# Layer-0 turn-back of aggregated rows fused with the layer-1 query scores: one matmul per tile against an identity widened by the query weights, with new PSUM placement and evacuation copies

A Trainium2 kernel in raw Bass, reviewed for correctness before it was run.

## The reference

~~~python
import numpy as np
import jax
import jax.numpy as jnp
def _softmax(x, axis=-1):
    return jax.nn.softmax(x, axis=axis)
def _gelu(x):
    return jax.nn.gelu(x, approximate=True)
def _silu(x):
    return jax.nn.silu(x)
def _sigmoid(x):
    return jax.nn.sigmoid(x)
def _layernorm(x, axis=-1, eps=1e-05):
    m = jnp.mean(x, axis=axis, keepdims=True)
    v = jnp.var(x, axis=axis, keepdims=True)
    return (x - m) / jnp.sqrt(v + eps)
def _scatter_add(tgt, idx, src, axis=0):
    return tgt.at[idx].add(src)
def _segment_sum(src, seg, n):
    return jax.ops.segment_sum(src, seg, n)
kernel_name = 'mk_gnn_resnorm_d2_gnn_r64_2f5480'
def setup_inputs(seed: int=0):
    np.random.seed(seed)
    _w = jnp.asarray
    def _rec_inputs():
        import jax
        import jax.numpy as jnp
        _gk = jax.random.key(seed)
        x = -0.0008691 + 1 * jax.random.normal(jax.random.fold_in(_gk, 1), (50000, 128), jnp.float32)
        src = jax.random.randint(jax.random.fold_in(_gk, 2), (12500,), 0, 50000, jnp.int32)
        dst = jax.random.randint(jax.random.fold_in(_gk, 3), (12500,), 0, 50000, jnp.int32)
        _o = jnp.argsort(dst, stable=True)
        src = src[_o]
        dst = dst[_o]
        edge_attr_128 = -8.513e-05 + 0.999844 * jax.random.normal(jax.random.fold_in(_gk, 12), (12500, 128), jnp.float32)
        edge_type_8 = jax.random.randint(jax.random.fold_in(_gk, 14), (12500,), 0, 8, jnp.int32)
        return (x, src, dst, edge_attr_128, edge_type_8)
    x, src, dst, edge_attr_128, edge_type_8 = _rec_inputs()
    def _L0_gnn_setup():
        import jax, jax.numpy as jnp
        import numpy as np
        N_NODES = 10000
        N_EDGES = 10000
        D = 128
        key = jax.random.key(seed)
        ks = jax.random.split(key, 10)
        sc = 1.0 / np.sqrt(D)
        return {'node_features': jax.random.normal(ks[0], (N_NODES, D), jnp.float32), 'edge_features': jax.random.normal(ks[1], (N_EDGES, D), jnp.float32), 'src': jax.random.randint(ks[2], (N_EDGES,), 0, N_NODES), 'dst': jax.random.randint(ks[3], (N_EDGES,), 0, N_NODES), 'W_node': jax.random.normal(ks[4], (D, D), jnp.float32) * sc, 'b_node': jnp.zeros((D,), jnp.float32), 'W_edge': jax.random.normal(ks[5], (D, D), jnp.float32) * sc, 'b_edge': jnp.zeros((D,), jnp.float32), 'W_msg': jax.random.normal(ks[6], (D, D), jnp.float32) * sc, 'b_msg': jnp.zeros((D,), jnp.float32)}
    _L0_gnn_all = _L0_gnn_setup()
    _L0_gnn_in = {k: v for k, v in _L0_gnn_all.items() if k in ('W_node', 'b_node', 'W_edge', 'b_edge', 'W_msg', 'b_msg')}
    del _L0_gnn_all
    def _L1_gnn_setup():
        import jax, jax.numpy as jnp
        import numpy as np
        N_NODES = 50000
        N_EDGES = 500000
        F_DIM = 128
        N_REL = 8
        N_LAYERS = 2
        NEG_SLOPE = 0.2
        def _segment_softmax(logits, seg, num_segments):
            m = jax.ops.segment_max(logits, seg, num_segments=num_segments)
            m = jax.lax.stop_gradient(m)
            e = jnp.exp(logits - m[seg])
            denom = jax.ops.segment_sum(e, seg, num_segments=num_segments)
            return e / (denom[seg] + 1e-16)
        def _rgat_layer(h, src, dst, edge_type, W, q, k, b):
            n = h.shape[0]
            xw = jnp.einsum('nf,rfg->rng', h, W)
            out_j = xw[edge_type, src]
            out_i = xw[edge_type, dst]
            logits = jax.nn.leaky_relu((out_i @ q + out_j @ k)[:, 0], NEG_SLOPE)
            alpha = _segment_softmax(logits, dst, n)
            agg = jax.ops.segment_sum(alpha[:, None] * out_j, dst, num_segments=n)
            return agg + b
        key = jax.random.key(seed)
        ks = jax.random.split(key, 6)
        x = jax.random.normal(ks[0], (N_NODES, F_DIM), dtype=jnp.float32)
        edge_index = jax.random.randint(ks[1], (2, N_EDGES), 0, N_NODES)
        edge_type = jax.random.randint(ks[2], (N_EDGES,), 0, N_REL)
        W = jax.random.normal(ks[3], (N_LAYERS, N_REL, F_DIM, F_DIM), dtype=jnp.float32) * (1.0 / np.sqrt(F_DIM)).astype(np.float32)
        att_q = jax.random.normal(ks[4], (N_LAYERS, F_DIM, 1), dtype=jnp.float32) * 0.1
        att_k = jax.random.normal(ks[5], (N_LAYERS, F_DIM, 1), dtype=jnp.float32) * 0.1
        bias = jnp.zeros((N_LAYERS, F_DIM), dtype=jnp.float32)
        return {'x': x, 'W': W, 'att_q': att_q, 'att_k': att_k, 'bias': bias, 'edge_index': edge_index, 'edge_type': edge_type}
    _L1_gnn_all = _L1_gnn_setup()
    _L1_gnn_in = {k: v for k, v in _L1_gnn_all.items() if k in ('W', 'att_q', 'att_k', 'bias')}
    del _L1_gnn_all
    return {'x': x, 'src': src, 'dst': dst, 'edge_attr_128': edge_attr_128, 'edge_type_8': edge_type_8, 'L0_gnn_W_node': _L0_gnn_in['W_node'], 'L0_gnn_b_node': _L0_gnn_in['b_node'], 'L0_gnn_W_edge': _L0_gnn_in['W_edge'], 'L0_gnn_b_edge': _L0_gnn_in['b_edge'], 'L0_gnn_W_msg': _L0_gnn_in['W_msg'], 'L0_gnn_b_msg': _L0_gnn_in['b_msg'], 'L1_gnn_W': _L1_gnn_in['W'], 'L1_gnn_att_q': _L1_gnn_in['att_q'], 'L1_gnn_att_k': _L1_gnn_in['att_k'], 'L1_gnn_bias': _L1_gnn_in['bias']}
def reference(x, src, dst, edge_attr_128, edge_type_8, L0_gnn_W_node, L0_gnn_b_node, L0_gnn_W_edge, L0_gnn_b_edge, L0_gnn_W_msg, L0_gnn_b_msg, L1_gnn_W, L1_gnn_att_q, L1_gnn_att_k, L1_gnn_bias):
    import jax
    import jax.numpy as jnp
    def _L0_gnn_ref(node_features, edge_features, src, dst, W_node, b_node, W_edge, b_edge, W_msg, b_msg):
        import jax, jax.numpy as jnp
        import numpy as np
        N_NODES = 10000
        N_EDGES = 10000
        D = 128
        h = node_features @ W_node.T + b_node
        e = edge_features @ W_edge.T + b_edge
        msg = h[src] + e
        msg = msg @ W_msg.T + b_msg
        n = node_features.shape[0]
        s = jax.ops.segment_sum(msg, dst, num_segments=n)
        deg = jax.ops.segment_sum(jnp.ones(dst.shape, msg.dtype), dst, num_segments=n)
        return s / jnp.maximum(deg, 1.0)[:, None]
    def _L1_gnn_ref(x, W, att_q, att_k, bias, edge_index, edge_type):
        import jax, jax.numpy as jnp
        import numpy as np
        N_NODES = 50000
        N_EDGES = 500000
        F_DIM = 128
        N_REL = 8
        N_LAYERS = 2
        NEG_SLOPE = 0.2
        def _segment_softmax(logits, seg, num_segments):
            m = jax.ops.segment_max(logits, seg, num_segments=num_segments)
            m = jax.lax.stop_gradient(m)
            e = jnp.exp(logits - m[seg])
            denom = jax.ops.segment_sum(e, seg, num_segments=num_segments)
            return e / (denom[seg] + 1e-16)
        def _rgat_layer(h, src, dst, edge_type, W, q, k, b):
            n = h.shape[0]
            xw = jnp.einsum('nf,rfg->rng', h, W)
            out_j = xw[edge_type, src]
            out_i = xw[edge_type, dst]
            logits = jax.nn.leaky_relu((out_i @ q + out_j @ k)[:, 0], NEG_SLOPE)
            alpha = _segment_softmax(logits, dst, n)
            agg = jax.ops.segment_sum(alpha[:, None] * out_j, dst, num_segments=n)
            return agg + b
        src, dst = (edge_index[0], edge_index[1])
        h = x
        for l in range(W.shape[0]):
            h = _rgat_layer(h, src, dst, edge_type, W[l], att_q[l], att_k[l], bias[l])
            h = jax.nn.relu(h)
        return h
    edge_index = jnp.stack([src, dst])
    x = _layernorm(x + _L0_gnn_ref(x, edge_attr_128, src, dst, L0_gnn_W_node, L0_gnn_b_node, L0_gnn_W_edge, L0_gnn_b_edge, L0_gnn_W_msg, L0_gnn_b_msg), axis=-1)
    x = _layernorm(x + _L1_gnn_ref(x, L1_gnn_W, L1_gnn_att_q, L1_gnn_att_k, L1_gnn_bias, edge_index, edge_type_8), axis=-1)
    return x
_drawn_inputs = setup_inputs
def setup_inputs(seed=0):
    import zlib
    import numpy as np
    out = dict(_drawn_inputs(seed))
    spreads = {'L0_gnn_b_node': (0.0, 0.293),
     'L0_gnn_b_edge': (0.0, 0.289),
     'L0_gnn_b_msg': (0.0, 0.268),
     'L1_gnn_bias': (0.0, 0.1)}
    factors = {'L1_gnn_att_q': 51.166, 'L1_gnn_att_k': 45.233}
    for name, (base, spread) in spreads.items():
        noise = np.random.default_rng([zlib.crc32(name.encode()), seed]).standard_normal(out[name].shape)
        drawn = base * np.exp(spread * noise) if base else spread * noise
        out[name] = jnp.asarray(drawn.astype(out[name].dtype))
    for name, factor in factors.items():
        out[name] = (out[name] * factor).astype(out[name].dtype)
    return out
~~~

## The kernel before

This version passed the check below.

Parts that the change does not touch are left out, as marked.

~~~python
from contextlib import ExitStack
import concourse.bass as bass
from concourse import mybir
ALU = mybir.AluOpType
ACT = mybir.ActivationFunctionType
AX = mybir.AxisListType
F32 = mybir.dt.float32
BF16 = mybir.dt.bfloat16
I32 = mybir.dt.int32
U8 = mybir.dt.uint8
P = 128
EPS = 1e-5
SLOPE = 0.2
BIG = 1.0e30
SKIP = 1.0e6
G = 7
class Tally:
    def __init__(self, eng, sem):
        self.eng, self.sem, self.n = eng, sem, 0
    def of(self, ins):
        ins.then_inc(self.sem, 1)
        self.n += 1
        return ins
    def wait(self, n=None):
        self.eng.wait_ge(self.sem, self.n if n is None else n)
    def step(self, ins):
        self.of(ins)
        self.wait()
def graph_layers(nc, x, src, dst, ea, typ, w_node, b_node, w_edge, b_edge, w_msg, b_msg, w_rel, att_q,
                 att_k, bias, out):
    N, D = x.shape
    E = src.shape[0]
    R = w_rel.shape[1]
    TL = -(-E // P)
    NG = TL // G
    EP = P * TL
    QF, LAST = E // P, E % P
    GD = G * D
    HALVES = ((0, 512), (512, GD))
    SL = TL
    SC = SL // 2
    assert SL == 2 * SC
    FULL, REST = E // SL, E % SL
    assert D == P and TL % G == 0 and NG % 2 == 0 and QF == TL - 1 and 0 < LAST < P
    assert FULL == P - 1 and 0 < REST < SL
    BR = 10
    BC = N // P // BR
    BREM = N - BC * BR * P
    assert BREM <= P and (N // P) % BR == 0
    SLOTS = 3
    K_A = 3
    K_H = [K_A + NG, K_A + NG + 1 + 13]
    K_M = [K_H[0] + 1, K_H[1] + 2]
    K_E = [K_H[1], BC + 1]
    END = NG * (R - 1)
    TURN = [0] + [5 * g - 1 - max(0, g - NG + 3) for g in range(1, NG)]
    HA = 8
    N0 = (TURN[HA - 1] + 4, TURN[NG - 1] + 4)
    PIECES = 8
    STORE = [n + 2 * (PIECES - 1) for n in N0]
    SUMS = [STORE[0] + 5 + 4 * g for g in range(HA)]
    for g in range(HA, NG):
        SUMS.append(max(SUMS[-1] + 4, STORE[1] + 5, (g + 1) * (R - 1) + (4 if g < NG - 1 else 2)))
    SPARE = HA - 1
    SPREAD = [max(STORE[g >= HA], (g + 1) * (R - 1)) for g in range(NG - 1)]
    SPREAD.append(max(STORE[1], SUMS[SPARE]) + 1)
    REFILLS = [g for g in range(NG) if g != SPARE] + [SPARE]
    SLOTS_ALL = SUMS[-1] + 10
    CARRIES = ("keys", "turn", "turn", "max", None, "sum", "whole", None)
    GS = G + G % 2
    W = 2 * BR + 2 * GS
    XD, XS = 2 * BR, 2 * BR + GS
    assert BR % 2 == 0
    assert 0 < K_E[1] - K_M[1] < NG and SUMS[HA] > STORE[1] + 2
    x1_table = nc.dram_tensor("x1_table", (EP, D), F32).ap()
    h1_table = nc.dram_tensor("h1_table", (EP, D), F32).ap()
    typ_rows = nc.dram_tensor("typ_rows", (TL, P), U8).ap()
    same_rows = nc.dram_tensor("same_rows", (TL, P), U8).ap()
    alpha_rows = nc.dram_tensor("alpha_rows", (TL, P), F32).ap()
    with ExitStack() as ctx:
        def sb(name, shape, dt=F32):
            return ctx.enter_context(nc.sbuf_tensor(name, shape, dt))
        def sem(name):
            return ctx.enter_context(nc.semaphore(name))
        xs = sb("xs", [P, TL, D])
        ys = sb("ys", [P, TL, D])
        xd = sb("xd", [P, TL, D])
        work = sb("work", [P, 2, GD])
        stage = sb("stage", [P, SLOTS * BR * D])
        opT = sb("opT", [P, 2, GD])
        typB = sb("typB", [P, 2, GD], U8)
        sameB = sb("sameB", [P, 2, GD], U8)
        wr = sb("wr", [P, R, D])
        q8c = sb("q8c", [P, TL, R])
        q8r = sb("q8r", [TL, R, P])
        mixed = sb("mixed", [P, 2, P])
        identS = sb("identS", [P, P + 2])
        carryF = sb("carryF", [TL, TL])
        carryB = sb("carryB", [TL, TL])
        relu_row = sb("relu_row", [P, 2, P])
        turn = sb("turn", [P, P + 1])
        far = sb("far", [1, TL])
        hotE = sb("hot_edges", [P, TL, R], U8)
        wqk = sb("wqk", [P, 2, 2 * R])
        qk = sb("qk", [P, 2, 2])
        bcol = sb("bcol", [P, 8])
        first = sb("first", [P, 2])
        tail = sb("tail", [P, 1])
        skip = sb("skip", [P, 1])
        keep = sb("keep", [TL, 2])
        epsc = sb("epsc", [P, 1])
        srcI = sb("srcI", [P, TL], I32)
        dstG = sb("dstG", [P, TL], I32)
        outI = sb("outI", [P, TL], I32)
        posI = sb("posI", [P, TL], I32)
        src1 = sb("src1", [P, TL])
        rcpC = sb("rcpC", [P, TL])
        same, nxt, pre, suf, gate, rcp, qR, t0, keyed = (sb("r_" + n, [TL, P]) for n in
                                                          ("same", "next", "pre", "suf", "gate", "rcp", "q", "t0", "keyed"))
        lg_a, fm_a, mx_a = (sb("r_" + n, [P, P]) for n in ("lg", "fm", "m"))
        colbf = sb("colbf", [P, 2, 2, SC + 1], BF16)
        st = sb("st", [P, 2, W, 3])
        sd = sb("sd", [P, 2, W])
        rs = sb("rs", [P, 2, W])
        nm = sb("nm", [P, 2, W])
        ps_y = ctx.enter_context(nc.psum_tensor("ps_y", [P, 2, 1024], F32))
        ps_t = ctx.enter_context(nc.psum_tensor("ps_t", [P, 1024], F32))
        ps_k = ctx.enter_context(nc.psum_tensor("ps_k", [P, 512], F32))
        ps_s = ctx.enter_context(nc.psum_tensor("ps_s", [P, 512], F32))
        ident = identS[:, 1:P + 1]
        m_node, m_edge = mixed[:, 0, :], mixed[:, 1, :]
        hot = mixed[0:TL].rearrange("p a b -> p (a b)").bitcast(U8).rearrange("p (r e) -> p r e", e=P)
        lg, fm, mx = (a[0:TL, :] for a in (lg_a, fm_a, mx_a))
        lgC, fmC, mxC = (a[:, 0:TL] for a in (lg_a, fm_a, mx_a))
        k8c = opT[:, 1, 0:TL * R].rearrange("p (t r) -> p t r", r=R)
        kcol = opT[:, 1, TL * R:TL * R + TL]
        S0 = 6 * G
        def scr(n, width=1):
            return xd[:, S0 + n:S0 + n + width, :].rearrange("p a b -> p (a b)")
        srcR, typR, dstR, prevR, nextR = (scr(n)[0:TL, :].bitcast(I32) for n in range(5))
        dstS, aboveS, diffS, lowS = (scr(5 + n)[:, 0:SL].bitcast(I32) for n in range(4))
        srcF, dstF, outF = (scr(9 + n)[0:TL, :] for n in range(3))
        w_sm = scr(12, 3).rearrange("p (a b) -> p a b", a=3)
        w_mT = scr(15)
        diags = scr(16, 2)[0:TL, 0:2 * TL]
        spread = scr(18, 2)[0:TL, :]
        typ8, same8 = (scr(21 + n)[0:TL, 0:P // 4].bitcast(U8) for n in range(2))
        ones = scr(55)
        wT = xd[:, S0 + 23:S0 + 23 + 2 * R, :]
        w_all = xd[:, S0 + 23 + 2 * R:S0 + 23 + 4 * R, :]
        srcB = work[:, 0, :].bitcast(I32)
        stepT = work[:, 1, :].bitcast(BF16).rearrange("p (u e) -> p u e", u=2)
        hits = wr[:, 0:4, :].rearrange("p a b -> p (a b)").bitcast(BF16)[:, 0:G * SC].rearrange("p (t c) -> p t c", c=SC)
        def slot(c):
            b = c % SLOTS
            return stage[:, b * BR * D:(b + 1) * BR * D].rearrange("p (r d) -> p r d", d=D)
        def grp(t, g):
            return t[:, g * G:g * G + G, :]
        def cols_of(t, g):
            return grp(t, g).rearrange("p a b -> p (a b)")
        def grpc(t, g):
            return t[:, g * G:g * G + G]
        def masked(n):
            return work[:, n % 3, :] if n % 3 < 2 else opT[:, 0, :]
        def alpha_home(g):
            return cols_of(xs, SPARE if g == NG - 1 else g)
        def back(t):
            return ps_s[:, t * P:(t + 1) * P] if t < 4 else ps_k[:, (t - 4) * P:(t - 3) * P]
        def wide(ap, n):
            return ap.unsqueeze(2).to_broadcast([ap.shape[0], ap.shape[1], n])
        def mid(ap, n):
            return ap.unsqueeze(1).to_broadcast([ap.shape[0], n, ap.shape[1]])
        src_in = sem("src_in"); idx_in = sem("idx_in"); par_in = sem("par_in"); w0_in = sem("w0_in"); w1_in = sem("w1_in")
        ea_in = [sem(f"ea_in{c}") for c in range(NG // 2)]
        flags_out = sem("flags_out"); srcB_in = sem("srcB_in")
        typB_in = [sem(f"typB_in{u}") for u in range(2)]
        sameB_in = [sem(f"sameB_in{u}") for u in range(2)]
        bulk_in = [sem(f"bulk_in{b}") for b in range(SLOTS)]
        bulk_out = [sem(f"bulk_out{b}") for b in range(SLOTS)]
        xs_in = [[sem(f"xs_in{j}{u}") for u in range(2)] for j in range(3)]
        xd_in = [sem(f"xd_in{u}") for u in range(2)]
        tab_out = [[sem(f"tab_out{j}{u}") for u in range(2)] for j in range(2)]
        rows_out = sem("rows_out")
        skips = sem("skips"); consts = sem("consts"); fills = sem("fills")
        src_f = sem("src_f"); src_T = sem("src_T"); src_r = sem("src_r"); flags_f = sem("flags_f")
        dst_f = sem("dst_f"); dst_T = sem("dst_T"); dst_r = sem("dst_r")
# ... lines 187 to 196 left out
        f_sum = sem("f_sum"); f_sd = sem("f_sd"); f_rs = sem("f_rs")
        f_rows = [sem(f"f_rows{j}") for j in range(3)]
        f_q = [sem(f"f_q{j}") for j in range(2)]; f_qs = [sem(f"f_qs{j}") for j in range(2)]
        q_T = sem("q_T"); q_used = sem("q_used")
        cy_in = sem("cy_in"); cy_ps = sem("cy_ps")
# ... lines 202 to 222 left out
        BLOCKS = ((0, Q16), (Q16, QF))
        WHOLE = ((0, 112), (112, FULL))
        N_IDX = 4 + 3 + 3 + 3 + 3 + 2
        N_PAR = 15
        block = ctx.enter_context(nc.Block())
        @block.sync
        def _(sp):
# ... lines 230 to 233 left out
            def src_spread(g):
                if (g + 1) * GD <= E:
                    sp.dma_start(srcB, src_pad[:, g * GD:(g + 1) * GD].to_broadcast([P, GD])).then_inc(srcB_in, 16)
                    return
                real = E - g * GD
                sp.dma_start(srcB[:, 0:real], src_pad[:, g * GD:E].to_broadcast([P, real])).then_inc(srcB_in, 16)
                sp.dma_start(srcB[:, real:GD], src_pad[:, 0:GD - real].to_broadcast([P, GD - real])).then_inc(srcB_in, 16)
            def same_spread(n):
                g = n % NG
                sp.dma_start(sameB[:, n % 2, :], same_flat[:, g * GD:(g + 1) * GD].to_broadcast([P, GD])).then_inc(sameB_in[n % 2], 16)
            def typ_spread(n):
                g = n % NG
                sp.dma_start(typB[:, n % 2, :], typ_flat[:, g * GD:(g + 1) * GD].to_broadcast([P, GD])).then_inc(typB_in[n % 2], 16)
            def edges(c):
                t0_, t1_ = 2 * c * G, min(2 * (c + 1) * G, QF)
                sp.dma_start(ys[:, t0_:t1_, :], ea[t0_ * P:t1_ * P].rearrange("(t p) d -> p t d", p=P)).then_inc(ea_in[c], 16)
                if t1_ == QF:
                    sp.dma_start(ys[0:LAST, QF, :], ea[QF * P:E]).then_inc(ea_in[c], 16)
                    sp.dma_start(ys[LAST:P, QF, :], ea[0:P - LAST]).then_inc(ea_in[c], 16)
            def bulk_step(k):
                b = (k - 1) % SLOTS
# ... lines 255 to 300 left out
            for g in range(NG + 1):
# ... lines 302 to 309 left out
                if g:
                    sp.wait_ge(f_rows[0], g)
                    sp.dma_start(grp(x1_rows, g - 1), grp(xd, g - 1)).then_inc(tab_out[0][(g - 1) % 2], 16)
                    bulk_step(K_A + g - 1)
                if g == NG - 1:
                    sp.wait_ge(p_ready, 1)
                    sp.dma_start(wr[:], w_rel[0].rearrange("r f g -> f r g")).then_inc(w0_in, 16)
            def alpha_store(j, half):
                sp.wait_ge(s_alpha[j], half + 1)
                if half:
                    for g in range(HA):
                        sp.wait_ge(al_in[g], 16 * (j + 1))
                    sp.dma_start(alpha_rows, lg).then_inc(al_out, 16)
                else:
                    sp.dma_start(alpha_rows[0:HA * G, :], lg[0:HA * G, :]).then_inc(al_out, 16)
                sp.wait_ge(al_out, 16 * (2 * j + half + 1))
            def alpha_spread(j, g):
                if g < NG - 1:
                    sp.wait_ge(m_used[j], (g + 1) * (R - 1))
                else:
                    sp.wait_ge(g_mul[j], SPARE + 1)
                sp.dma_start(alpha_home(g), alpha_flat[:, g * GD:(g + 1) * GD].to_broadcast([P, GD])).then_inc(al_in[g], 16)
            def sums_step(j, g):
                sp.wait_ge(g_scan[j], g + 1)
# ... lines 334 to 336 left out
            def h1_store(g):
                sp.wait_ge(f_rows[1], g + 1)
                sp.dma_start(grp(h1_rows, g), grp(ys, g)).then_inc(tab_out[1][g % 2], 16)
            for j in range(2):
                for k in range(K_H[j], K_M[j] - 1):
# ... lines 342 to 364 left out
                        sp.wait_ge(m_used[0], END)
                        sp.dma_start(wr[:], w_rel[1].rearrange("r f g -> f r g")).then_inc(w1_in, 16)
        @block.gpsimd
        def _(pool):
            nc.gpsimd.memset(dstR, N).then_inc(fills, 1)
            nc.gpsimd.memset(prevR, -1).then_inc(fills, 1)
            nc.gpsimd.memset(nextR, -1).then_inc(fills, 1)
            nc.gpsimd.memset(dstS, N).then_inc(fills, 1)
            nc.gpsimd.memset(aboveS, -1).then_inc(fills, 1)
            nc.gpsimd.memset(ones, 1.0).then_inc(consts, 1)
            nc.gpsimd.memset(epsc[:], EPS).then_inc(consts, 1)
            nc.gpsimd.memset(identS[:], 0.0).then_inc(consts, 1)
            nc.gpsimd.memset(turn[:], 0.0).then_inc(consts, 1)
            nc.gpsimd.memset(skip[:], 0.0).then_inc(consts, 1)
            pool.wait_ge(consts, 5)
            nc.gpsimd.affine_select(out=skip[:], in_=skip[:], compare_op=ALU.is_ge, fill=-BIG,
                                    base=HA * G - 1, pattern=[[0, 1]], channel_multiplier=-1).then_inc(skips, 1)
            nc.gpsimd.affine_select(out=identS[:], in_=identS[:], compare_op=ALU.not_equal, fill=1.0, base=1,
                                    pattern=[[-1, P + 2]], channel_multiplier=1).then_inc(consts, 1)
            def gather(g, buf, table, idx, sems, bound=None, first=None):
                u = g % 2
                if g >= 2:
                    pool.wait_ge(sems[u], 16 * G * (g // 2))
                for t in range(g * G, g * G + G):
                    if first is not None:
                        behind(g, first + t - g * G)
                    extra = {} if bound is None else dict(bounds_check=bound, oob_is_err=False)
                    nc.gpsimd.indirect_dma_start(
                        out=buf[:, t, :], out_offset=None, in_=table,
                        in_offset=bass.IndirectOffsetOnAxis(ap=idx[:, t:t + 1], axis=0), **extra).then_inc(sems[u], 16)
            def behind(g, n):
                i = g - 2
                if g == 0:
                    if n == G:
                        pool.wait_ge(mix_p, 1)
                    elif n == G + 1:
                        pool.wait_ge(cy_ps, 1)
# ... lines 402 to 412 left out
                elif i < 1:
                    return
                elif n == 0:
                    pool.wait_ge(a_T, 3 * i + 2)
# ... lines 417 to 443 left out
            for j in range(2):
# ... lines 445 to 447 left out
                for g in range(NG):
                    pool.wait_ge((a_norm, refill)[j], g + 1 if j == 0 else REFILLS.index(g) + 1)
                    gather(g, xs, (x1_table, h1_table)[j], posI, xs_in[j + 1], EP - 1)
            for b in range(SLOTS):
                pool.wait_ge(bulk_out[b], 16 * len(range(b, BC + 1, SLOTS)))
            for g in range(NG):
                pool.wait_ge(f_rows[2], g + 1)
                for t in range(g * G, g * G + G):
                    if g == NG - 1:
                        pool.wait_ge(f_rows[2], t - g * G + NG)
                    nc.gpsimd.indirect_dma_start(
                        out=out, out_offset=bass.IndirectOffsetOnAxis(ap=outI[:, t:t + 1], axis=0),
# ... lines 460 to 462 left out
        def _(pe):
            identQ = ident[0:TL, 0:TL]
            pe.wait_ge(consts, 6)
            pe.wait_ge(src_f, 1)
            pe.transpose(ps_s[:, 0:TL], srcF, identQ).then_inc(src_T, 1)
            pe.wait_ge(dst_f, 1)
            pe.transpose(ps_t[:, 512:512 + TL], dstF, identQ)
            pe.transpose(ps_t[:, 512 + P:512 + P + TL], outF, identQ).then_inc(dst_T, 1)
            pe.wait_ge(diag_r, 1)
            pe.matmul(ps_k[0:TL, P:P + 2 * TL], ones[0:TL, 0:TL], diags, start=True, stop=True).then_inc(diag_p, 1)
            pe.wait_ge(par_in, 16 * N_PAR)
            pe.transpose(ps_t[:, 0:P], w_sm[:, 0, :], ident).then_inc(wmT_p, 1)
            for a in range(2 * R):
                mm = pe.transpose(ps_y[:, a // R, a % R * P:(a % R + 1) * P], w_all[:, a, :], ident)
            mm.then_inc(wrT_p, 1)
            pe.wait_ge(wmT_s, 1)
            pe.matmul(ps_t[:, P:2 * P], w_sm[:, 1, :], w_mT, start=True, stop=True)
            pe.matmul(ps_t[:, 2 * P:3 * P], w_sm[:, 2, :], w_mT, start=True, stop=True)
            pe.wait_ge(bsum_r, 1)
            pe.matmul(ps_t[:, 3 * P:3 * P + 1], w_mT, bcol[:, 2:3], start=True, stop=True).then_inc(mix_p, 1)
            uses = [0]
            def carry_product(mat, rhs, n):
                uses[0] += 1
                pe.wait_ge(cy_in, uses[0])
                pe.matmul(ps_s[0:TL, 0:n], mat[:], rhs, start=True, stop=True).then_inc(cy_ps, 1)
            def carry_turn():
                uses[0] += 1
                pe.wait_ge(cy_in, uses[0])
                pe.transpose(ps_s[:, 0:P], turn[:, 0:P], ident).then_inc(cy_ps, 1)
            carry_product(carryF, t0[:, P - 1:P], 1)
            pe.wait_ge(deg_r, 1)
# ... lines 494 to 496 left out
            def turn_group(buf, g):
                pe.wait_ge(a_Ts, turned[0])
                for t in range(g * G, g * G + G):
                    mm = pe.transpose(ps_t[:, (t - g * G) * P:(t - g * G + 1) * P], buf[:, t, :], ident)
                mm.then_inc(a_T, 1)
                turned[0] += 1
            def query_scores(j, g, ready, n):
                pe.wait_ge(ready, n)
                if g:
                    pe.wait_ge(f_qs[j], g)
                for t in range(G):
                    mm = pe.matmul(ps_k[:, 3 * P + t * R:3 * P + (t + 1) * R], ys[:, g * G + t, :], wqk[:, 0, j * R:(j + 1) * R],
                                   start=True, stop=True)
                mm.then_inc(f_q[j], 1)
            def positions(g):
                pe.wait_ge(p_step, g + 1)
                for t in range(G):
                    o = ps_y[:, 1, t * P:t * P + SC + 1]
                    for u in range(2):
                        for w in range(2):
                            mm = pe.matmul(o, stepT[:, u, t * P:(t + 1) * P], colbf[:, w, u, :],
                                           start=(u == w == 0), stop=(u == w == 1))
                mm.then_inc(p_row, 1)
            def turn_xs(g):
                pe.wait_ge(xs_in[0][g % 2], (g // 2 + 1) * (16 * G))
                turn_group(xs, g)
            def messages(g):
                if g % 2 == 0:
                    pe.wait_ge(ea_in[g // 2], 16 if g < NG - 2 else 48)
                turn_group(ys, g)
                pe.wait_ge(a_Ts, turned[0])
                if g:
                    pe.wait_ge(a_ys, g)
                for lo, hi in HALVES:
                    pe.matmul(ps_y[:, 0, lo:hi], m_node, opT[:, 0, lo:hi], start=True, stop=False)
                    mm = pe.matmul(ps_y[:, 0, lo:hi], m_edge, opT[:, 1, lo:hi], start=False, stop=True)
                mm.then_inc(a_msg, 1)
            for a in range(2 * R):
                mm = pe.matmul(ps_k[:, 2 * a:2 * a + 2], wT[:, a, :], qk[:, a // R, :], start=True, stop=True)
            mm.then_inc(wqk_p, 1)
            def rows_scores(g):
                pe.wait_ge(f_rows[0], g + 1)
                turn_group(xd, g)
                pe.wait_ge(x_used, min(g + 2, NG))
# ... lines 541 to 548 left out
            for g in range(NG):
# ... lines 550 to 553 left out
                if g >= 2:
                    pe.wait_ge(f_qs[0], g - 1)
                pe.wait_ge(a_scan, g + 1)
                for t in range(G):
                    mm = pe.transpose(back(t), ys[:, g * G + t, :], ident)
                mm.then_inc(x_T, 1)
                if g < NG - 1:
                    messages(g + 1)
# ... lines 562 to 570 left out
            def ps_t_free(*until):
                for s_, n in held[0]:
                    pe.wait_ge(s_, n)
                held[0] = until
            def layer(j):
                def turn_rows(g):
                    pe.wait_ge(xs_in[j + 1][g % 2], (g // 2 + 1) * (16 * G))
                    ps_t_free((m_Ts[j], g + 1))
                    for t in range(G):
                        mm = pe.transpose(ps_t[:, t * P:(t + 1) * P], xs[:, g * G + t, :], ident)
                    mm.then_inc(m_T[j], 1)
                def back_rows(g):
                    pe.wait_ge(g_act[j], g + 1)
                    if j == 0:
                        ps_t_free((f_rows[1], g + 1), (f_qs[1], g + 1))
                    else:
                        ps_t_free((last_used, g + 1))
                    for t in range(G):
                        mm = pe.transpose(ps_t[:, t * P:(t + 1) * P], ys[:, g * G + t, :], ident)
                    if j == 0:
                        for t in range(G):
                            mm = pe.matmul(ps_t[:, GD + t * R:GD + (t + 1) * R], ys[:, g * G + t, :], wqk[:, 0, R:2 * R],
                                           start=True, stop=True)
                    mm.then_inc(g_T[j], 1)
                def carry(p):
                    kind = CARRIES[p]
                    if kind == "keys":
                        uses[0] += 1
                        pe.wait_ge(cy_in, uses[0])
                        pe.transpose(ps_s[0:TL, 0:P], kcol, ident).then_inc(cy_ps, 1)
                    elif kind == "turn":
                        carry_turn()
                    elif kind == "max":
                        carry_product(carryB, mx[:, 0:1], 1)
                    elif kind == "sum":
                        carry_product(carryF, fm[:, P - 1:P], 1)
                    elif kind == "whole":
                        carry_product(carryB, rcp[:, 0:1], 1)
                def key_scores(g):
                    pe.wait_ge(m_Ts[j], g + 1)
                    if g:
                        pe.wait_ge(k_c[j], g)
                    for t in range(G):
                        mm = pe.matmul(ps_k[:, t * R:(t + 1) * R], xs[:, g * G + t, :], wqk[:, 1, j * R:(j + 1) * R],
                                       start=True, stop=True)
                    mm.then_inc(k_s[j], 1)
                def product(g, r, n):
                    u = g % 2
                    if r:
                        pe.wait_ge(m_mask[j], n + 1)
                    for lo, hi in HALVES:
                        rows = masked(n)[:, lo:hi] if r else cols_of(xs, g)[:, lo:hi]
                        mm = pe.matmul(ps_y[:, u, lo:hi], wr[:, r, :], rows, start=(r == 0), stop=(r == R - 1))
                    if r:
                        mm.then_inc(m_used[j], 1)
                pe.wait_ge(f_qs[j], NG)
                for r in range(R):
                    mm = pe.transpose(ps_y[0:TL, 1, r * P:(r + 1) * P], q8c[:, :, r], ident)
                mm.then_inc(q_T, 1)
                turn_rows(0)
                pe.wait_ge(w_diff, j + 1)
                for n in range(SLOTS_ALL):
# ... lines 633 to 653 left out
                    if n == STORE[1] + 1:
                        uses[0] += 1
                        pe.wait_ge(cy_in, uses[0])
                        pe.matmul(ps_s[:, 0:1], ident[0:TL, HA * G - 1:HA * G].to_broadcast([TL, P]), keep[:, 1:2],
                                  start=True, stop=True).then_inc(cy_ps, 1)
            for j in range(2):
                layer(j)
        @block.scalar
        def _(act):
            a = nc.scalar
            def copy(o, i_):
                return a.activation(o, i_, ACT.Copy)
            def out_of_psum(o, i_, producer, n, done):
                act.wait_ge(producer, n)
                copy(o, i_).then_inc(done, 1)
            act.dma_start(w_sm[:, 0, :], w_msg).then_inc(par_in, 16)
            act.dma_start(w_sm[:, 1, :], w_node).then_inc(par_in, 16)
# ... lines 671 to 680 left out
            act.wait_ge(wmT_p, 1)
            copy(w_mT, ps_t[:, 0:P]).then_inc(wmT_s, 1)
            act.wait_ge(wrT_p, 1)
            copy(wT[:, 0:R, :], ps_y[:, 0, :].rearrange("p (a b) -> p a b", b=P))
            copy(wT[:, R:2 * R, :], ps_y[:, 1, :].rearrange("p (a b) -> p a b", b=P)).then_inc(wrT_s, 1)
            act.wait_ge(mix_p, 1)
            copy(m_node, ps_t[:, P:2 * P]).then_inc(mix_s, 1)
            copy(m_edge, ps_t[:, 2 * P:3 * P]).then_inc(mix_s, 1)
            def root(k, lo, hi):
                h = k % 2
                return a.activation(sd[:, h, lo:hi], st[:, h, lo:hi, 2], ACT.Sqrt, bias=epsc[:, 0:1], scale=1.0 / D)
            def bulk_norm(k, half, rows=range(BR)):
                h, c, done = k % 2, k - half, (b_norm1, b_norm2)[half]
                for r in rows:
                    n = half * BR + r
                    ins = a.activation(slot(c)[:, r, :], slot(c)[:, r, :], ACT.Identity,
                                       bias=nm[:, h, n:n + 1], scale=rs[:, h, n:n + 1])
                if rows[-1] == BR - 1:
                    ins.then_inc(done, 1)
            def bulk_step(k, first=True, second=True):
                act.wait_ge(b_sum, k + 1)
                root(k, 0 if first else BR, 2 * BR if second else BR).then_inc(b_sd, 1)
                act.wait_ge(b_rs, k + 1)
                if first:
                    bulk_norm(k, 0)
                if second:
                    bulk_norm(k, 1)
            def norm_rows(buf, g, h, o, done, each=False):
                for t in range(G):
                    ins = a.activation(buf[:, g * G + t, :], buf[:, g * G + t, :], ACT.Identity,
                                       bias=nm[:, h, o + t:o + t + 1], scale=rs[:, h, o + t:o + t + 1])
                    if each or t == G - 1:
                        ins.then_inc(done, 1)
            def query_scores_out(j, g):
                out_of_psum(grp(q8c, g), ps_k[:, 3 * P:3 * P + G * R].rearrange("p (t r) -> p t r", r=R), f_q[j], g + 1, f_qs[j])
            turned = [0]
            def turned_out(o):
                turned[0] += 1
                out_of_psum(o, ps_t[:, 0:GD], a_T, turned[0], a_Ts)
            def messages_out(g):
                act.wait_ge(a_msg, g + 1)
                a.activation(cols_of(ys, g), ps_y[:, 0, 0:GD], ACT.Identity, bias=bcol[:, 4:5]).then_inc(a_ys, 1)
            act.wait_ge(wqk_p, 1)
            copy(wqk[:], ps_k[:, 0:4 * R].rearrange("p (a c) -> p c a", c=2)).then_inc(wqk_s, 1)
            act.wait_ge(c_r, 1)
            turned_out(opT[:, 0, :])
            act.wait_ge(b_sum, 1)
            root(0, 0, BR).then_inc(b_sd, 1)
            turned_out(opT[:, 1, :])
            act.wait_ge(b_rs, 1)
            bulk_norm(0, 0)
            messages_out(0)
            for k in range(1, K_A):
                bulk_step(k)
            for g in range(NG + 1):
                k = K_A + g - 1
                h = k % 2
                if g:
                    act.wait_ge(b_rs, k + 1)
                if g == NG:
                    norm_rows(xd, g - 1, h, XD, f_rows[0])
                if g:
                    bulk_norm(k, 0, range(BR // 2))
# ... lines 744 to 752 left out
                if 0 < g < NG:
                    norm_rows(xd, g - 1, h, XD, f_rows[0])
                if g:
                    bulk_norm(k, 1, range(BR // 2))
                if g < NG - 1:
                    messages_out(g + 1)
                if g:
                    turned_out(cols_of(ys, g - 1))
                    bulk_norm(k, 1, range(BR // 2, BR))
                    norm_rows(xs, g - 1, h, XS, a_norm)
                if g < NG:
                    act.wait_ge(b_sum, k + 2)
                    root(k + 1, 0, W).then_inc(b_sd, 1)
            query_scores_out(0, NG - 1)
            for j in range(2):
                def rows_T(g):
                    out_of_psum(cols_of(xs, g), ps_t[:, 0:GD], m_T[j], g + 1, m_Ts[j])
                def keys_out(g):
                    out_of_psum(grp(k8c, g), ps_k[:, 0:G * R].rearrange("p (t r) -> p t r", r=R), k_s[j], g + 1, k_c[j])
                def products_out(g):
                    out_of_psum(cols_of(ys, g), ps_y[:, g % 2, 0:GD], m_used[j], (g + 1) * (R - 1), m_ys[j])
                for k in range(K_H[j], K_M[j] - 1):
                    bulk_step(k)
                def relu_sums(g):
                    act.wait_ge(g_scan[j], g + 1)
                    a.activation(cols_of(ys, g), cols_of(ys, g), ACT.Relu, bias=bcol[:, 5 + j:6 + j]).then_inc(g_act[j], 1)
                def fill(g):
                    copy(grp(xs, g), mid(relu_row[:, 0, :], G)).then_inc(refill, 1)
                def h1_out(g):
                    act.wait_ge(g_T[0], g + 1)
                    copy(cols_of(ys, g), ps_t[:, 0:GD]).then_inc(f_rows[1], 1)
                    copy(grp(q8c, g), ps_t[:, GD:GD + G * R].rearrange("p (t r) -> p t r", r=R)).then_inc(f_qs[1], 1)
                def last_norm(g):
                    act.wait_ge(f_sum, g + 1)
                    root(g, XD, XD + G).then_inc(f_sd, 1)
                    act.wait_ge(f_rs, g + 1)
                    norm_rows(xd, g, g % 2, XD, f_rows[2], each=g == NG - 1)
                k = K_M[j] - 1
                act.wait_ge(b_sum, k + 1)
                root(k, 0, 2 * BR).then_inc(b_sd, 1)
                rows_T(0)
                act.wait_ge(b_rs, k + 1)
                bulk_norm(k, 0, range(BR // 2))
                for n in range(SLOTS_ALL):
                    g, r = n // (R - 1), n % (R - 1) + 1
                    k = K_M[j] + g
                    if n == 0:
                        bulk_norm(k - 1, 0, range(BR // 2, BR))
                    if k <= K_E[j] and r in (2, 3):
                        bulk_norm(k - 1, 1, range((r - 2) * BR // 2, (r - 1) * BR // 2))
# ... lines 803 to 838 left out
        def _(dve):
            v = nc.vector
            T = Tally(dve, pro)
            STT, TT, TS = v.scalar_tensor_tensor, v.tensor_tensor, v.tensor_scalar
# ... lines 843 to 864 left out
            dve.wait_ge(dst_T, 1)
            T.of(TS(dstG[:], ps_t[:, 512:512 + TL], float(N - 1), None, ALU.min))
            T.step(v.tensor_copy(outI[:], ps_t[:, 512 + P:512 + P + TL]))
            dve.sem_inc(dst_r, 1)
            T.of(TS(lowS, diffS, 255, None, ALU.bitwise_and))
# ... lines 870 to 873 left out
            T.of(v.tensor_copy(colbf[:, 1, :, 0:SC], runs))
            dve.wait_ge(consts, 6)
            T.of(TS(diags[:, 0:TL], ident[0:TL, 0:TL], pre[:, P - 1:P], None, ALU.mult))
            T.step(TS(diags[:, TL:2 * TL], ident[0:TL, 0:TL], suf[:, 0:1], None, ALU.mult))
            dve.sem_inc(diag_r, 1)
            def spread_steps(g):
                dve.wait_ge(srcB_in, 16 * (g + 1 if g < NG - 1 else g + 2))
                T.of(TS(stepT[:, 0, :], srcB, first[:, 0:1], None, ALU.is_ge))
                T.wait()
# ... lines 883 to 918 left out
            def scales(k, lo, hi):
                dev, mean, r_, n_ = sd[:, k % 2, lo:hi], st[:, k % 2, lo:hi, 1], rs[:, k % 2, lo:hi], nm[:, k % 2, lo:hi]
                T.step(v.reciprocal(r_, dev))
                return STT(n_, mean, -1.0, r_, ALU.mult, ALU.mult)
            def pair_stats(h, o, rows):
                both = rows.rearrange("p a d -> p d a")
                return v.bn_stats(st[:, h, o:o + 2, :].rearrange("p a c -> p (a c)"), both)
# ... lines 926 to 943 left out
            def bulk_scales(k, lo=0, hi=2 * BR):
                dve.wait_ge(b_sd, k + 1)
                scales(k, lo, hi).then_inc(b_rs, 1)
            def bulk_step(k, first=True, second=True):
                if first:
                    bulk_first(k)
# ... lines 950 to 1026 left out
            for j in range(2):
# ... lines 1028 to 1116 left out
                def weighted(g):
# ... lines 1118 to 1121 left out
                    dve.wait_ge(al_in[g], 16 * (j + 1))
                    TT(cols_of(ys, g), alpha_home(g), cols_of(ys, g), ALU.mult).then_inc(g_mul[j], 1)
                    dve.wait_ge(g_mul[j], g + 1)
                    running_sums(g, (1 + j) * NG + g, g_scan[j])
# ... lines 1126 to 1166 left out
_INS = ['x', 'src', 'dst', 'edge_attr_128', 'edge_type_8', 'L0_gnn_W_node', 'L0_gnn_b_node', 'L0_gnn_W_edge',
        'L0_gnn_b_edge', 'L0_gnn_W_msg', 'L0_gnn_b_msg', 'L1_gnn_W', 'L1_gnn_att_q', 'L1_gnn_att_k', 'L1_gnn_bias']
def kernel(**inputs):
# ... lines 1170 to 1174 left out
    for name in _INS:
        a = np.ascontiguousarray(inputs[name])
        arrays[f"in_{name}"] = a
        args.append(nc.dram_tensor(f"in_{name}", a.shape, mybir.dt.from_np(a.dtype), kind="ExternalInput").ap())
    args.append(nc.dram_tensor("out_0", inputs["x"].shape, F32, kind="ExternalOutput").ap())
# ... lines 1180 to 1183 left out
~~~

## The change

After layer 0, each tile of ReLU'd sums was transposed back to row layout by one PE instruction and multiplied by the layer-1 query weights by another. The change appends the eight query columns to the identity matrix, so one matmul with a 136-column moving operand returns both the transposed rows and the scores. Three 136-column results fit in each of the two `ps_t` banks, and the seventh goes to a spare range of `ps_k`. ScalarE then evacuates rows and scores with strided copies, keeping the existing `f_rows[1]` and `f_qs[1]` signals.

~~~diff
--- before.py
+++ after.py
@@ -93,9 +93,9 @@
         wr = sb("wr", [P, R, D])
         q8c = sb("q8c", [P, TL, R])
         q8r = sb("q8r", [TL, R, P])
         mixed = sb("mixed", [P, 2, P])
-        identS = sb("identS", [P, P + 2])
+        identS = sb("identS", [P, P + 1 + R])
         carryF = sb("carryF", [TL, TL])
         carryB = sb("carryB", [TL, TL])
         relu_row = sb("relu_row", [P, 2, P])
         turn = sb("turn", [P, P + 1])
@@ -127,8 +127,10 @@
         ps_t = ctx.enter_context(nc.psum_tensor("ps_t", [P, 1024], F32))
         ps_k = ctx.enter_context(nc.psum_tensor("ps_k", [P, 512], F32))
         ps_s = ctx.enter_context(nc.psum_tensor("ps_s", [P, 512], F32))
         ident = identS[:, 1:P + 1]
+        identW = identS[:, 1:P + 1 + R]
+        QW = P + R
         m_node, m_edge = mixed[:, 0, :], mixed[:, 1, :]
         hot = mixed[0:TL].rearrange("p a b -> p (a b)").bitcast(U8).rearrange("p (r e) -> p r e", e=P)
         lg, fm, mx = (a[0:TL, :] for a in (lg_a, fm_a, mx_a))
         lgC, fmC, mxC = (a[:, 0:TL] for a in (lg_a, fm_a, mx_a))
@@ -163,8 +165,13 @@
         def masked(n):
             return work[:, n % 3, :] if n % 3 < 2 else opT[:, 0, :]
         def alpha_home(g):
             return cols_of(xs, SPARE if g == NG - 1 else g)
+        def row_scored(t):
+            if t == G - 1:
+                return ps_k[:, P:P + QW]
+            o = t // 3 * 512 + t % 3 * QW
+            return ps_t[:, o:o + QW]
         def back(t):
             return ps_s[:, t * P:(t + 1) * P] if t < 4 else ps_k[:, (t - 4) * P:(t - 3) * P]
         def wide(ap, n):
             return ap.unsqueeze(2).to_broadcast([ap.shape[0], ap.shape[1], n])
@@ -379,9 +386,9 @@
             pool.wait_ge(consts, 5)
             nc.gpsimd.affine_select(out=skip[:], in_=skip[:], compare_op=ALU.is_ge, fill=-BIG,
                                     base=HA * G - 1, pattern=[[0, 1]], channel_multiplier=-1).then_inc(skips, 1)
             nc.gpsimd.affine_select(out=identS[:], in_=identS[:], compare_op=ALU.not_equal, fill=1.0, base=1,
-                                    pattern=[[-1, P + 2]], channel_multiplier=1).then_inc(consts, 1)
+                                    pattern=[[-1, P + 1 + R]], channel_multiplier=1).then_inc(consts, 1)
             def gather(g, buf, table, idx, sems, bound=None, first=None):
                 u = g % 2
                 if g >= 2:
                     pool.wait_ge(sems[u], 16 * G * (g // 2))
@@ -585,13 +592,12 @@
                         ps_t_free((f_rows[1], g + 1), (f_qs[1], g + 1))
                     else:
                         ps_t_free((last_used, g + 1))
                     for t in range(G):
-                        mm = pe.transpose(ps_t[:, t * P:(t + 1) * P], ys[:, g * G + t, :], ident)
-                    if j == 0:
-                        for t in range(G):
-                            mm = pe.matmul(ps_t[:, GD + t * R:GD + (t + 1) * R], ys[:, g * G + t, :], wqk[:, 0, R:2 * R],
-                                           start=True, stop=True)
+                        if j == 0:
+                            mm = pe.matmul(row_scored(t), ys[:, g * G + t, :], identW, start=True, stop=True)
+                        else:
+                            mm = pe.transpose(ps_t[:, t * P:(t + 1) * P], ys[:, g * G + t, :], ident)
                     mm.then_inc(g_T[j], 1)
                 def carry(p):
                     kind = CARRIES[p]
                     if kind == "keys":
@@ -720,8 +726,10 @@
             def messages_out(g):
                 act.wait_ge(a_msg, g + 1)
                 a.activation(cols_of(ys, g), ps_y[:, 0, 0:GD], ACT.Identity, bias=bcol[:, 4:5]).then_inc(a_ys, 1)
             act.wait_ge(wqk_p, 1)
+            act.wait_ge(consts, 6)
+            copy(identS[:, P + 1:P + 1 + R], ps_k[:, 2 * R:4 * R].rearrange("p (a c) -> p c a", c=2)[:, 0, :])
             copy(wqk[:], ps_k[:, 0:4 * R].rearrange("p (a c) -> p c a", c=2)).then_inc(wqk_s, 1)
             act.wait_ge(c_r, 1)
             turned_out(opT[:, 0, :])
             act.wait_ge(b_sum, 1)
@@ -779,10 +787,14 @@
                 def fill(g):
                     copy(grp(xs, g), mid(relu_row[:, 0, :], G)).then_inc(refill, 1)
                 def h1_out(g):
                     act.wait_ge(g_T[0], g + 1)
-                    copy(cols_of(ys, g), ps_t[:, 0:GD]).then_inc(f_rows[1], 1)
-                    copy(grp(q8c, g), ps_t[:, GD:GD + G * R].rearrange("p (t r) -> p t r", r=R)).then_inc(f_qs[1], 1)
+                    rows, six = ys[:, g * G:g * G + G - 1, :], slice(g * G, g * G + G - 1)
+                    both = ps_t[:].rearrange("p (b c) -> p b c", b=2)[:, :, 0:3 * QW].rearrange("p b (t c) -> p b t c", c=QW)
+                    copy(rows.rearrange("p (b t) d -> p b t d", b=2), both[:, :, :, 0:P])
+                    copy(ys[:, g * G + G - 1, :], row_scored(G - 1)[:, 0:P]).then_inc(f_rows[1], 1)
+                    copy(q8c[:, six, :].rearrange("p (b t) r -> p b t r", b=2), both[:, :, :, P:QW])
+                    copy(q8c[:, g * G + G - 1, :], row_scored(G - 1)[:, P:QW]).then_inc(f_qs[1], 1)
                 def last_norm(g):
                     act.wait_ge(f_sum, g + 1)
                     root(g, XD, XD + G).then_inc(f_sd, 1)
                     act.wait_ge(f_rs, g + 1)
~~~

## The check

The check is the build for the chip, then a run in the instruction-level simulator with its race detector on. The run must end, and the outputs must be finite and agree with the reference within bounds. The ways it can end:

A. it passes
B. a data race: two accesses to the same memory (SBUF, PSUM or DRAM) that nothing orders, a PSUM bank conflict among them
C. a semaphore race: a wait that different increments can meet, or an increment or clear that is not ordered with a wait and can change what the wait sees
D. deadlock or hang: instructions wait on each other for ever, whether the build finds the cycle, the simulator stops, or the run times out
E. NaN or inf turns up in an output or on the way
F. wrong values: finite, but they differ from the reference by more than the check allows
G. a read of memory that was never written or still holds another tile's data, or an access out of bounds
H. the build refuses the kernel: no space, an operand or instruction that the hardware rules do not allow, or a check of the builder such as low-precision accumulation
I. the chip stops the program with an error

## The review, before the run

**Arithmetic and layout.** `pe.matmul(row_scored(t), ys[:, g * G + t, :], identW, ...)` yields `ys.T @ [I | Wq]`, so columns 0:128 are the transpose and 128:136 the scores. The weights come from `ps_k[:, 2 * R:4 * R]` with `c=2`, index 0, which equals `wqk[:, 0, R:2 * R]`. That is correct for layer 1. An fp32 multiply by an identity adds only zeros to finite values, so numerics look safe.

**Bounds.** With QW = 136, tiles 0-2 end at column 408 of bank 0 and tiles 3-5 at column 920 of `ps_t`. Tile 6 takes `ps_k` columns 128:264. No output crosses a bank. The `both` view reads only columns 0:408 of each bank, all written. Its three free dimensions match the output shapes, and tile order `b*3+t` agrees with `row_scored`.

**`identS`.** Growth is 28 bytes per partition. The tensors sum to about 211,000 of about 212,800 usable bytes before padding, which is tight but probably fits. The select covers all 137 columns. ScalarE waits `consts` 6 before overwriting 129:137, and existing `ident` readers stop at column 128. A hidden shifted view reaching column 129 would break. The likely shifts are TL = 98 wide and end near column 100. The write precedes the copy that raises `wqk_s`, as the old `wqk` read needed.

**Signals in `h1_out`.** Two row copies precede `f_rows[1]`, and two score copies precede `f_qs[1]`. Each semaphore still rises once per group. Signalling on the last of several in-order ScalarE copies is already used for `wrT_s`. The next `back_rows` or `turn_rows` waits on both through `ps_t_free`, so tile 6 is not overwritten early by its own successor. Layer 1 begins with `pe.wait_ge(f_qs[j], NG)`, so the last `ps_k` read precedes its key scores.

**Accumulation bits.** Every matmul involved is a lone `start=True, stop=True`; clearing bits in the `ps_k` bank harms no open group.

**Least trusted: the `ps_k` bank in layer 0.** `ps_k` is 512 fp32, one bank. `key_scores(g)` writes columns 0:56 and `keys_out(g)` reads them on ScalarE. `back_rows` now writes columns 128:264 of the same bank, and `h1_out` reads them. The columns are disjoint, but the Trainium skill's "PSUM — Partial Sum Buffer" says a PE write and a ScalarE read in the same bank and quadrant collide even at different columns.

The phases do meet. TURN[12] = 58 and TURN[13] = 62. STORE[0] = 52, so SUMS[0] = 57 and SUMS[1] = 61. Key scores and their copy follow a turn by one to three slots, so keys 12 and 13 occupy roughly 59-61 and 63-65. The turn-back of sums 0 and 1 follows scan and ReLU, at roughly 59-61 and 63-65 too.

`back_rows(g)` waits on `g_act[j]` and on whatever `ps_t_free` holds; it never waits on `k_c[0]`. If `relu_sums(0)` precedes `keys_out(12)` on ScalarE, PE may write tile 6 while `keys_out(12)` reads the bank.

In the other order, `key_scores(g)` waits only on `m_Ts` and `k_c`, not `f_qs[1]`, so it may write while `h1_out` reads tile 6. A `turn_rows` between `back_rows` and `key_scores` would order them, but the intervals suggest the turn often comes first.

The older code guards this bank: `pe.wait_ge(f_qs[0], g - 1)` precedes the `back(t)` transposes although their columns are disjoint from the query scores. No equivalent guard was added. The exact slots are in lines not shown, so a fortunate ScalarE order (`keys_out` before `relu_sums`) could still save it.

**Deadlock.** The only new wait is `consts` 6, raised unconditionally by GpSimd.

A 0.37, B 0.48, C 0.01, D 0.02, E 0.01, F 0.04, G 0.02, H 0.04, I 0.01

Forecast: B

## The result

The version failed with a data race.

~~~text
PsumBankConflict: PSUM bank conflict (core 0): Activation READ(ps_k) and the earlier PE WRITE(ps_k) both use PSUM bank 6, partitions 0-31, and nothing orders them: the earlier instruction is PE instruction #1325 and engine Activation is only synchronized with PE instructions through #1316. Two engines may not access one 2048-byte PSUM bank within the same 32-partition quadrant at the same time, reads included and whether or not their bytes overlap (here partitions 0-127 on PE and 0-127 on Activation): the bank is one single-ported RAM per partition and the hardware does not arbitrate. On trn2 the NEFF runs to completion and NRT reports TRAINIUM_NC_ERROR_TYPE_PSUM_COLLISION (NRT_EXEC_COMPLETED_WITH_ERR, code 1004), a colliding read can return corrupted data and a colliding Activation or DVE write is mostly dropped; measured for every pairing of a PE write, an Activation read or write and a DVE read or write in one block, clean across quadrants and across banks. Order the two with a semaphore wait, or put them on different banks. (neuron-cc's scheduler fences such pairs, in a pass concourse does not run; Tile serializes the accesses to each PSUM bank.)
Prior Instruction I-3923 :  PE Matmult out=[dt.float32@ps_k_set+48:[[512, 128], [1, 8]]] in=[dt.float32@wqk_set+16:[[32, 128], [1, 8]], dt.float32@xs_set+11520:[[12544, 128], [1, 128]]] start_tensor_calc=True stop_tensor_calc=True tile_size=(128, 128) tile_position=(0, 0)  update:S[k_s0]++1
Current Instruction I-6023 : ACT Activation out=[dt.float32@ys_set+768:[[12544, 128], [1, 128]]] in=[dt.float32@ps_k_set+128:[[512, 128], [1, 128]], 0, 1, 0] func=ActivationFunctionType.Copy  update:S[f_rows1]++1
~~~

## The repair

A later version passed the same check. Against the failing version:

~~~diff
--- before.py
+++ after.py
@@ -160,23 +160,24 @@
             return t[:, g * G:g * G + G, :]
         def cols_of(t, g):
             return grp(t, g).rearrange("p a b -> p (a b)")
         def grpc(t, g):
             return t[:, g * G:g * G + G]
         def masked(n):
             return work[:, n % 3, :] if n % 3 < 2 else opT[:, 0, :]
         def alpha_home(g):
             return cols_of(xs, SPARE if g == NG - 1 else g)
-        def row_scored(t):
-            if t == G - 1:
-                return ps_k[:, P:P + QW]
+        def scored(t):
             o = t // 3 * 512 + t % 3 * QW
             return ps_t[:, o:o + QW]
+        def scored_last(b):
+            o = b * 512 + 3 * QW
+            return ps_t[:, o:o + (P // 2, P // 2 + R)[b]]
         def back(t):
             return ps_s[:, t * P:(t + 1) * P] if t < 4 else ps_k[:, (t - 4) * P:(t - 3) * P]
         def wide(ap, n):
             return ap.unsqueeze(2).to_broadcast([ap.shape[0], ap.shape[1], n])
         def mid(ap, n):
             return ap.unsqueeze(1).to_broadcast([ap.shape[0], n, ap.shape[1]])
         src_in = sem("src_in"); idx_in = sem("idx_in"); par_in = sem("par_in"); w0_in = sem("w0_in"); w1_in = sem("w1_in")
         ea_in = [sem(f"ea_in{c}") for c in range(NG // 2)]
         flags_out = sem("flags_out"); srcB_in = sem("srcB_in")
@@ -587,20 +588,24 @@
                         mm = pe.transpose(ps_t[:, t * P:(t + 1) * P], xs[:, g * G + t, :], ident)
                     mm.then_inc(m_T[j], 1)
                 def back_rows(g):
                     pe.wait_ge(g_act[j], g + 1)
                     if j == 0:
                         ps_t_free((f_rows[1], g + 1), (f_qs[1], g + 1))
                     else:
                         ps_t_free((last_used, g + 1))
                     for t in range(G):
-                        if j == 0:
-                            mm = pe.matmul(row_scored(t), ys[:, g * G + t, :], identW, start=True, stop=True)
+                        row = ys[:, g * G + t, :]
+                        if j == 0 and t < G - 1:
+                            pe.matmul(scored(t), row, identW, start=True, stop=True)
+                        elif j == 0:
+                            pe.matmul(scored_last(0), row, identW[:, 0:P // 2], start=True, stop=True)
+                            mm = pe.matmul(scored_last(1), row, identW[:, P // 2:QW], start=True, stop=True)
                         else:
                             mm = pe.transpose(ps_t[:, t * P:(t + 1) * P], ys[:, g * G + t, :], ident)
                     mm.then_inc(g_T[j], 1)
                 def carry(p):
                     kind = CARRIES[p]
                     if kind == "keys":
                         uses[0] += 1
                         pe.wait_ge(cy_in, uses[0])
                         pe.transpose(ps_s[0:TL, 0:P], kcol, ident).then_inc(cy_ps, 1)
@@ -783,23 +788,25 @@
                     bulk_step(k)
                 def relu_sums(g):
                     act.wait_ge(g_scan[j], g + 1)
                     a.activation(cols_of(ys, g), cols_of(ys, g), ACT.Relu, bias=bcol[:, 5 + j:6 + j]).then_inc(g_act[j], 1)
                 def fill(g):
                     copy(grp(xs, g), mid(relu_row[:, 0, :], G)).then_inc(refill, 1)
                 def h1_out(g):
                     act.wait_ge(g_T[0], g + 1)
                     rows, six = ys[:, g * G:g * G + G - 1, :], slice(g * G, g * G + G - 1)
-                    both = ps_t[:].rearrange("p (b c) -> p b c", b=2)[:, :, 0:3 * QW].rearrange("p b (t c) -> p b t c", c=QW)
+                    banks = ps_t[:].rearrange("p (b c) -> p b c", b=2)
+                    both = banks[:, :, 0:3 * QW].rearrange("p b (t c) -> p b t c", c=QW)
                     copy(rows.rearrange("p (b t) d -> p b t d", b=2), both[:, :, :, 0:P])
-                    copy(ys[:, g * G + G - 1, :], row_scored(G - 1)[:, 0:P]).then_inc(f_rows[1], 1)
+                    copy(ys[:, g * G + G - 1, :].rearrange("p (b d) -> p b d", b=2),
+                         banks[:, :, 3 * QW:3 * QW + P // 2]).then_inc(f_rows[1], 1)
                     copy(q8c[:, six, :].rearrange("p (b t) r -> p b t r", b=2), both[:, :, :, P:QW])
-                    copy(q8c[:, g * G + G - 1, :], row_scored(G - 1)[:, P:QW]).then_inc(f_qs[1], 1)
+                    copy(q8c[:, g * G + G - 1, :], scored_last(1)[:, P // 2:]).then_inc(f_qs[1], 1)
                 def last_norm(g):
                     act.wait_ge(f_sum, g + 1)
                     root(g, XD, XD + G).then_inc(f_sd, 1)
                     act.wait_ge(f_rs, g + 1)
                     norm_rows(xd, g, g % 2, XD, f_rows[2], each=g == NG - 1)
                 k = K_M[j] - 1
                 act.wait_ge(b_sum, k + 1)
                 root(k, 0, 2 * BR).then_inc(b_sd, 1)
                 rows_T(0)
~~~

## Why

**The fault.** The change moved the seventh tile of each layer-0 turn-back out of `ps_t` and into the bank of the key scores. The lines are `return ps_k[:, P:P + QW]` in `row_scored`, the matmul into it in `back_rows`, and the two copies from `row_scored(G - 1)` in `h1_out`. `ps_k` is 512 fp32 wide, which is one 2 KiB bank. `key_scores` already writes columns 0:56 of it on PE during the same layer. Columns 128:264 are disjoint from those, but the rule is per bank and quadrant.

**The two instructions in the message.**
- The PE write goes to `ps_k_set+48` for 8 columns, so t = 6 in `key_scores` (48 / R). Its moving operand at `wqk_set+16` is the layer-0 half of the key weights. Its stationary operand at `xs_set+11520` is tile 11520 / 128 = 90 = 12 * 7 + 6. This is the last matmul of `key_scores(12)`, layer 0.
- The Activation read starts at `ps_k_set+128`, writes `ys_set+768` and raises `f_rows1`. 768 / 128 is tile 6, so this is the second copy of `h1_out(0)`.

**The order of events.** `h1_out(0)` begins with `act.wait_ge(g_T[0], g + 1)`, which the last matmul of `back_rows(0)` raises. PE finishes in program order, so ScalarE is ordered after everything up to that matmul. The write is reported as #1325 with ScalarE synchronized only through #1316, so `key_scores(12)` follows `back_rows(0)` on PE. The gap of nine fits the seven matmuls of `key_scores(12)` and two more between; the message does not say which.

`key_scores(12)` waits only for `m_Ts[0]` at 13 and `k_c[0]` at 12. Neither depends on `h1_out(0)`. PE may therefore run on into bank 6 while ScalarE still has tile 6 to read there.

Before the change this was safe. Rows and scores both lay in `ps_t`, whose next user goes through `ps_t_free` and waits for `f_rows[1]` and `f_qs[1]`. `key_scores` never touches `ps_t`, so it needed no such wait.

**The repair.** It keeps tile 6 in `ps_t`. After three 136-column tiles, each bank has columns 408:512 free, which is 104 and too few for 136. `scored_last(b)` splits the result: 64 columns at 408:472 in the first bank, and 64 + 8 at 408:480 in the second (`ps_t` columns 920:992). Two matmuls with the same stationary row fill them. `h1_out` joins the row halves through `banks[:, :, 3 * QW:3 * QW + P // 2]` and takes the scores from `scored_last(1)[:, P // 2:]`.

This is a cure. `back_rows` and `h1_out` no longer touch `ps_k`, and the existing `ps_t_free` waits cover the whole result. The price is one more matmul per group in layer 0. `g_T` is still raised by the last matmul, and the score copy that raises `f_qs[1]` is still last.

The names `scored`, `row` and `banks` are incidental. The wider `identS`, its affine select, the `consts` wait and the weight copy are untouched, and the later version passed with them.

**Not settled.** The message reports one conflict; later groups, or the opposite pair of a tile-6 write against a `keys_out` read, may have raced as well. Keeping tile 6 in `ps_k` with extra waits on `f_qs[1]` and `k_c[0]` is not run, and its effect on PE and ScalarE order is unknown.

## On a chip

It can do harm: the Trainium skill's "PSUM — Partial Sum Buffer" says a TensorE write and a ScalarE read in one bank and quadrant raise `PSUM_COLLISION` (status 1004) even at disjoint columns, and that the colliding read mostly returns wrong data, which here would corrupt rows or scores of tile 6. It happens only if the two accesses overlap in time; the run shows they are unordered, not that they overlap, and ScalarE copies six tiles before it reads tile 6.

## The review in hindsight

The review forecast the right letter and named the bank. The deciding step was to treat `ps_k` as one bank rather than as columns, and then to list the waits of its other PE writer: "`key_scores(g)` waits only on `m_Ts` and `k_c`, not `f_qs[1]`, so it may write while `h1_out` reads tile 6." The message reports that pair. The slot arithmetic also placed keys 12 beside sums 0, and those are the two groups in the message.

One flaw is real but small. The review put first the case in which PE writes tile 6 while `keys_out(12)` reads. That needs `key_scores(12)` before `back_rows(0)` on PE. The run shows the reverse order, so for these groups `keys_out(12)`, which waits on `k_s`, is already ordered after the tile-6 write. Asking separately, for each PE order, which ScalarE read is left uncovered would have separated the two cases. The order itself lies in lines left out.

The comparison with the older guard `pe.wait_ge(f_qs[0], g - 1)` was sound evidence that disjoint columns in `ps_k` had needed ordering before.

## What to carry to other kernels

When a change moves an output into spare columns of a PSUM tensor, list every other reader and writer of that 2 KiB bank, and find a wait that orders each pair on different engines. Disjoint columns do not help; the rule is per bank and 32-partition quadrant. Waits that protected the old location need not cover the new one, so splitting the result to stay in a bank already guarded can be better than borrowing room in another.
